# Sharing the equal-pair search between the Vector and Scalar engines: first-column comparison by Square and Relu, with new semaphores and recounted waits

A Trainium2 kernel in raw Bass, reviewed for correctness before it was run.

## The reference

~~~python
import numpy as np
import jax
import jax.numpy as jnp
def _softmax(x, axis=-1):
    return jax.nn.softmax(x, axis=axis)
def _gelu(x):
    return jax.nn.gelu(x, approximate=True)
def _silu(x):
    return jax.nn.silu(x)
def _sigmoid(x):
    return jax.nn.sigmoid(x)
def _layernorm(x, axis=-1, eps=1e-05):
    m = jnp.mean(x, axis=axis, keepdims=True)
    v = jnp.var(x, axis=axis, keepdims=True)
    return (x - m) / jnp.sqrt(v + eps)
def _scatter_add(tgt, idx, src, axis=0):
    return tgt.at[idx].add(src)
def _segment_sum(src, seg, n):
    return jax.ops.segment_sum(src, seg, n)
kernel_name = 'mk_gnn_resnorm_d2_gnn_r32_2c7373'
def setup_inputs(seed: int=0):
    np.random.seed(seed)
    _w = jnp.asarray
    def _rec_inputs():
        import jax
        import jax.numpy as jnp
        _gk = jax.random.key(seed)
        x = -0.0002117 + 1 * jax.random.normal(jax.random.fold_in(_gk, 1), (3125, 256), jnp.float32)
        src = jax.random.randint(jax.random.fold_in(_gk, 2), (50000,), 0, 3125, jnp.int32)
        dst = jnp.minimum((3125 * jax.random.uniform(jax.random.fold_in(_gk, 3), (50000,)) ** 2.0).astype(jnp.int32), 99999)
        _o = jnp.argsort(dst, stable=True)
        src = src[_o]
        dst = dst[_o]
        edge_attr_3 = -1.09012e-05 + 0.99985 * jax.random.normal(jax.random.fold_in(_gk, 12), (50000, 3), jnp.float32)
        edge_weight = jax.random.uniform(jax.random.fold_in(_gk, 14), (50000,), jnp.float32, 0.0, 1)
        return (x, src, dst, edge_attr_3, edge_weight)
    x, src, dst, edge_attr_3, edge_weight = _rec_inputs()
    def _L0_gnn_setup():
        import jax, jax.numpy as jnp
        import numpy as np
        N_NODES = 3125
        NNZ = 100000
        DIM = 256
        HOPS = 3
        key = jax.random.key(seed)
        ks = jax.random.split(key, 8)
        m = jax.random.normal(ks[0], (N_NODES, DIM), dtype=jnp.float32)
        vals = jax.random.uniform(ks[1], (NNZ,), dtype=jnp.float32)
        scale = 1.0 / np.sqrt(DIM)
        Wn = jax.random.normal(ks[2], (HOPS, DIM, DIM), dtype=jnp.float32) * scale
        bn = jax.random.normal(ks[3], (HOPS, DIM), dtype=jnp.float32) * 0.01
        Ws = jax.random.normal(ks[4], (HOPS, DIM, DIM), dtype=jnp.float32) * scale
        bs = jax.random.normal(ks[5], (HOPS, DIM), dtype=jnp.float32) * 0.01
        rows = jax.random.randint(ks[6], (NNZ,), 0, N_NODES, dtype=jnp.int64)
        cols = jax.random.randint(ks[7], (NNZ,), 0, N_NODES, dtype=jnp.int64)
        return {'m': m, 'vals': vals, 'Wn': Wn, 'bn': bn, 'Ws': Ws, 'bs': bs, 'rows': rows, 'cols': cols}
    _L0_gnn_all = _L0_gnn_setup()
    _L0_gnn_in = {k: v for k, v in _L0_gnn_all.items() if k in ('Wn', 'bn', 'Ws', 'bs')}
    del _L0_gnn_all
    def _L1_gnn_setup():
        import jax, jax.numpy as jnp
        import numpy as np
        N = 50000
        E = 12500
        IN = 256
        H = 8
        D = 32
        EF = 3
        key = jax.random.key(seed)
        ks = jax.random.split(key, 8)
        x = jax.random.normal(ks[0], (N, IN), dtype=jnp.float32)
        edge_index = jax.random.randint(ks[1], (2, E), 0, N, dtype=jnp.int64)
        edge_attr = jax.random.normal(ks[2], (E, EF), dtype=jnp.float32)
        W = jax.random.normal(ks[3], (H * D, IN), dtype=jnp.float32) * np.float32(np.sqrt(2.0 / (IN + H * D)))
        a_src = jax.random.normal(ks[4], (H, D), dtype=jnp.float32) * np.float32(np.sqrt(2.0 / (H + D)))
        a_dst = jax.random.normal(ks[5], (H, D), dtype=jnp.float32) * np.float32(np.sqrt(2.0 / (H + D)))
        edge_W = jax.random.normal(ks[6], (H * D, EF), dtype=jnp.float32) * np.float32(np.sqrt(2.0 / (EF + H * D)))
        edge_b = jnp.zeros((H * D,), dtype=jnp.float32)
        bias = jnp.zeros((H * D,), dtype=jnp.float32)
        return {'x': x, 'W': W, 'a_src': a_src, 'a_dst': a_dst, 'edge_W': edge_W, 'edge_b': edge_b, 'bias': bias, 'edge_attr': edge_attr, 'edge_index': edge_index}
    _L1_gnn_all = _L1_gnn_setup()
    _L1_gnn_in = {k: v for k, v in _L1_gnn_all.items() if k in ('W', 'a_src', 'a_dst', 'edge_W', 'edge_b', 'bias')}
    del _L1_gnn_all
    return {'x': x, 'src': src, 'dst': dst, 'edge_attr_3': edge_attr_3, 'edge_weight': edge_weight, 'L0_gnn_Wn': _L0_gnn_in['Wn'], 'L0_gnn_bn': _L0_gnn_in['bn'], 'L0_gnn_Ws': _L0_gnn_in['Ws'], 'L0_gnn_bs': _L0_gnn_in['bs'], 'L1_gnn_W': _L1_gnn_in['W'], 'L1_gnn_a_src': _L1_gnn_in['a_src'], 'L1_gnn_a_dst': _L1_gnn_in['a_dst'], 'L1_gnn_edge_W': _L1_gnn_in['edge_W'], 'L1_gnn_edge_b': _L1_gnn_in['edge_b'], 'L1_gnn_bias': _L1_gnn_in['bias']}
def reference(x, src, dst, edge_attr_3, edge_weight, L0_gnn_Wn, L0_gnn_bn, L0_gnn_Ws, L0_gnn_bs, L1_gnn_W, L1_gnn_a_src, L1_gnn_a_dst, L1_gnn_edge_W, L1_gnn_edge_b, L1_gnn_bias):
    import jax
    import jax.numpy as jnp
    def _L0_gnn_ref(m, vals, Wn, bn, Ws, bs, rows, cols):
        import jax, jax.numpy as jnp
        import numpy as np
        N_NODES = 3125
        NNZ = 100000
        DIM = 256
        HOPS = 3
        N = m.shape[0]
        hop_num = Wn.shape[0]
        H = m
        for i in range(hop_num):
            msg = H[cols] * vals[:, None]
            Hn = jax.ops.segment_sum(msg, rows, num_segments=N)
            Hn = Hn @ Wn[i].T + bn[i]
            Hs = H @ Ws[i].T + bs[i]
            H = Hn + Hs
            if i != hop_num - 1:
                H = jax.nn.elu(H)
        return H
    def _L1_gnn_ref(x, W, a_src, a_dst, edge_W, edge_b, bias, edge_attr, edge_index):
        import jax, jax.numpy as jnp
        import numpy as np
        N = 50000
        E = 12500
        IN = 256
        H = 8
        D = 32
        EF = 3
        n = x.shape[0]
        h = (x @ W.T).reshape(n, H, D)
        src, dst = (edge_index[0], edge_index[1])
        h_src = h[src]
        h_dst = h[dst]
        alpha = jnp.einsum('ehd,hd->eh', h_src, a_src) + jnp.einsum('ehd,hd->eh', h_dst, a_dst)
        enc = jax.nn.relu(edge_attr @ edge_W.T + edge_b).reshape(-1, H, D)
        alpha = alpha + jnp.sum(enc * h_dst, axis=-1)
        alpha = jnp.where(alpha >= 0, alpha, 0.2 * alpha)
        amax = jax.ops.segment_max(alpha, dst, num_segments=n)
        ex = jnp.exp(alpha - amax[dst])
        denom = jax.ops.segment_sum(ex, dst, num_segments=n)
        attn = ex / jnp.maximum(denom[dst], 1e-10)
        out = jax.ops.segment_sum(h_src * attn[..., None], dst, num_segments=n)
        return out.reshape(n, H * D) + bias
    edge_index = jnp.stack([src, dst])
    x = _layernorm(x + _L0_gnn_ref(x, edge_weight, L0_gnn_Wn, L0_gnn_bn, L0_gnn_Ws, L0_gnn_bs, src, dst), axis=-1)
    x = _layernorm(x + _L1_gnn_ref(x, L1_gnn_W, L1_gnn_a_src, L1_gnn_a_dst, L1_gnn_edge_W, L1_gnn_edge_b, L1_gnn_bias, edge_attr_3, edge_index), axis=-1)
    return x
_drawn_inputs = setup_inputs
def setup_inputs(seed=0):
    import zlib
    import numpy as np
    out = dict(_drawn_inputs(seed))
    spreads = {'L1_gnn_edge_b': (0.0, 0.8), 'L1_gnn_bias': (0.0, 0.1)}
    factors = {'edge_attr_3': 2.862,
     'L0_gnn_bn': 7.26,
     'L0_gnn_bs': 6.295,
     'L1_gnn_a_src': 3.332,
     'L1_gnn_a_dst': 8.0}
    for name, (base, spread) in spreads.items():
        noise = np.random.default_rng([zlib.crc32(name.encode()), seed]).standard_normal(out[name].shape)
        drawn = base * np.exp(spread * noise) if base else spread * noise
        out[name] = jnp.asarray(drawn.astype(out[name].dtype))
    for name, factor in factors.items():
        out[name] = (out[name] * factor).astype(out[name].dtype)
    return out
~~~

## The kernel before

This version passed the check below.

Parts that the change does not touch are left out, as marked.

~~~python
from contextlib import ExitStack
import numpy as np
import concourse.bass as bass
from concourse import mybir
F32 = mybir.dt.float32
BF16 = mybir.dt.bfloat16
I32 = mybir.dt.int32
ALU = mybir.AluOpType
ACT = mybir.ActivationFunctionType
X = mybir.AxisListType.X
P = 128
SHIFT = 7
N = 3125
D = 256
E = 50000
HOPS = 3
HEADS = 8
HD = D // HEADS
EF = 3
U = 8
NW = 26
USED = (N + P - 1) // P
FULLW = N // P
EC = 392
LAST = E - (P - 1) * EC
PADN = USED * P
GROUPS = EC // U
REC = 8
HX = D + HEADS
HW = HD + 1
HR = HX + HEADS
FC = 32
BIG = 1.0e38
EPS = 1e-5
HI = 32
UP = 30
WEIGHED = 14
RUNG = 12
LOW = 512
LOW_BITS = 9
TAILW = 64
LOK = P
DST_BEAT = 1.05
PAD_STEP = 7
FINAL = [(0, 9, 9), (9, 18, 18), (18, USED, 21)]
NC = 416
NCD = NC + 16
NB = NC // 16
NQ = NC // 4
GC = 512
OWN_GROUPS = 4
OWN = 2 * OWN_GROUPS * GC
GW = GC // P
NG = (N + GC - 1) // GC
TAIL = N - (NG - 1) * GC
NT = USED * P
NA = 10
MIDWAY = 14
WBITS = 5
LOCAL = 9
SPLITS = 11
ROWS_STORED = 2 * (NG - 1)
BEATS = [n * USED + w + 1 for n in range(HOPS * NG) for w in range(USED) if n % NG < NG - 1 or w % 4 == 0]
WIDE = PADN * GC
TAIL0 = (NG - 1) * WIDE
SPARE0 = TAIL0 + PADN * TAILW + 4 * TAILW
CELLS = 10038528
FILLS = 18
FILL = CELLS // (P * FILLS)
FOUND = U * (U + 1) // 2 * P
assert GC == LOW and TAIL <= TAILW and SPARE0 + P * U <= CELLS and P * FILLS * FILL == CELLS and CELLS < 1 << 24
assert GROUPS % 2 == 1 and PADN * (PADN + 1) + PADN < 1 << 24
assert (P - 1) * PAD_STEP + NCD <= N
assert USED <= 1 << WBITS and 4 * WBITS <= 24
assert 0 < LAST < EC and EC % U == 0
assert NC % 16 == 0 and NC % U == 0 and NC >= (E + USED * (P - 1)) // P
def build(nc, x, src, dst, edge_attr, edge_weight, Wn, bn, Ws, bs, W, a_src, a_dst, edge_W, edge_b, bias, out):
    with ExitStack() as ctx:
        def sb(name, shape, dt=F32, where=ctx):
            return where.enter_context(nc.sbuf_tensor(name, shape, dt))
        def sem(name):
            return ctx.enter_context(nc.semaphore(name))
        def dram(name, shape):
            return nc.dram_tensor(name, shape, F32, kind="Internal").ap()
        rows_dst = dram("rows_by_dst", [P * NCD, REC])
        adj = dram("adjacency", [CELLS, 1])
# ... lines 87 to 135 left out
        b_cols = sb("b_cols", [P, 2, HOPS, 2], F32, work)
        headmask = sb("headmask", [P, P // HD], F32, work)
        a_blocks = sb("a_blocks", [P, 2, 2 * HEADS], F32, work)
        ew4 = sb("ew4", [4, D], F32, work)
        ew_parts = sb("ew_parts", [4, 3, D], BF16, work)
        w_parts = sb("w_parts", [P, EC, 3], BF16, work)
        cell = sb("cell", [P, EC], F32, work)
        stride = sb("stride", [P, EC], F32, work)
        key_f = sb("key_f", [P, EC + U], F32, work)
        kst = sb("kst", [P, 2, U], F32, work)
        spare_f = sb("spare_f", [P, U], F32, work)
        not_before = sb("not_before", [P, U * P], BF16, work)
        found = sb("found", [P, 2, FOUND], BF16, work)
        ahead = sb("ahead", [P, 2, P], BF16, work)
        matched = sb("matched", [P, 2], F32, work)
        w_first = sb("w_first", [P, 2, 3], BF16, work)
        left = sb("left", [P, 2, U], F32, work)
        to_cell = sb("to_cell", [P, 2, U], F32, work)
        total = sb("total", [P, EC], F32, work)
        hi_d = sb("hi_d", [P, EC, 2], BF16, work)
        lo_d = sb("lo_d", [P, EC, 2], BF16, work)
        dst_f = sb("dst_f", [P, EC], F32, work)
        ident_w = sb("ident_w", [P, P], BF16, work)
        earlier = sb("earlier", [P, 2 * P], F32, work)
        ohlo = sb("ohlo", [P, 2, U, LOK], BF16, work)
        TERMS = 2 * P + LOK + 1
        terms = sb("terms", [P, 4, TERMS], F32, work)
        ohhiT = sb("ohhiT", [HI, U, P], F32, work)
        ohhi_t = sb("ohhi_t", [P, 2, U, HI], BF16, work)
        hist = sb("hist", [HI, LOK], F32, work)
        hist_sum = sb("hist_sum", [HI, LOK], F32, work)
# ... lines 167 to 224 left out
        psum = ctx.enter_context(nc.psum_tensor("psum", [P, 8 * 512], F32))
# ... lines 226 to 228 left out
        s_blank = sem("pads_cleared")
        s_in = sem("edge_values_loaded")
        s_ends_in = sem("edge_ends_loaded")
        s_pad = sem("pads_keyed")
        s_rec = sem("records_built")
        s_fill = sem("rows_prefilled")
        s_keys = sem("keys_split")
        s_kst = sem("keys_staged")
        s_row = sem("keys_broadcast")
        s_zero = sem("adjacency_cleared_by_gpsimd")
        s_zero2 = sem("adjacency_cleared_by_sync")
        s_later = sem("later_edges_marked")
        s_cell = sem("cell_step")
        s_wp = sem("weights_split")
        s_dup = sem("equal_pairs_found")
        s_left = sem("last_of_equal_pairs_chosen")
        s_taken = sem("first_column_taken_by_group_in_front")
        s_tot = sem("equal_pairs_summed")
        s_ptot = sem("pair_totals_ready")
        s_adj = sem("totals_added_to_adjacency")
        s_adj_last = sem("totals_of_last_column_added_to_adjacency")
        s_place = sem("dst_places_ready")
        s_hkey = sem("dst_keys_split")
        s_lo = sem("low_onehots_built")
        s_hi = sem("window_onehots_built")
        s_hist = sem("histogram_step")
        s_hd = sem("window_starts_step")
        s_hiT = sem("window_onehot_transposed")
        s_hiTs = sem("window_onehot_stored")
        s_drow = sem("dst_keys_broadcast")
        s_tab = sem("table_copied")
# ... lines 260 to 383 left out
        G_BANK = (0, 4, 4)
# ... lines 385 to 392 left out
        def _(sp):
# ... lines 394 to 425 left out
            sp.wait_ge(s_fill, 2)
            sp.dma_start(rows_dst.rearrange("(p c) k -> p (c k)", p=P), pads[:, :]).then_inc(s_fill, 16)
            for m in range(1, 2 * HOPS + 1):
                sp.wait_ge(s_wT_pe, m)
                mat = W if m == 2 * HOPS else (Wn, Ws)[m % 2][m // 2]
                sp.dma_start(wraw[:, :, :], mat.rearrange("(a p) k -> p a k", p=P)).then_inc(s_w, 16)
            sp.wait_ge(s_split, 5)
            sp.wait_ge(s_ones, 1)
            for j in range(4):
# ... lines 435 to 438 left out
                for b in range(3):
                    r0 = FC * j + 27 + b
                    sp.dma_start(ew_j[r0:r0 + 1, j, :], ew_parts[EF:EF + 1, b, :]).then_inc(s_small, 16)
            sp.wait_ge(s_adj, 16 * (EC - GROUPS))
            sp.wait_ge(s_adj_last, 16 * GROUPS)
            sp.wait_ge(s_place, GROUPS)
            sp.wait_ge(s_upd, U // 2 * GROUPS)
            sp.wait_ge(s_tab, U // 2 * GROUPS + 1)
            def store_rows(w0, w1):
                sp.wait_ge(s_kept, min(w1, USED))
                rows = nodes(hh_dram)[:, w0:w1, :]
                sp.dma_start(rows[:, :, 0:HX], x0[:, w0:w1, :]).then_inc(s_hst, 16)
                sp.dma_start(rows[:, :, HX:HR], s_src[:, w0:w1, :]).then_inc(s_hst, 16)
            for k in range(HOPS):
                for g in range(NG):
# ... lines 454 to 465 left out
            for g in range(NQ):
                sp.wait_ge(s_g[g % 4], 64 * (g // 4 + 1))
                sp.dma_start(he_dram[g, :, :].rearrange("p (c d) -> p c d", c=4),
                             gath[:, g % 4, :, 0:HX]).then_inc(s_keep[g % 4], 16)
            def load_kept(g):
                sp.dma_start(gath[:, g % 4, :, 0:HX],
# ... lines 472 to 494 left out
            for w0, w1, split_at in FINAL:
                for a, b, s_done in ((w0, split_at, s_fin), (split_at, w1, s_fin_v)):
# ... lines 497 to 500 left out
                    else:
                        on_vector += b - a
                    sp.wait_ge(s_done, on_act if s_done is s_fin else on_vector)
                    full = min(b, FULLW)
                    sp.dma_start(nodes(out[a * P:full * P, :]), hcur[:, a:full, :]).then_inc(s_out, 16)
# ... lines 506 to 509 left out
        def _(pool):
            pool.memset(identf[:, :], 0.0).then_inc(s_lane, 1)
            pool.wait_ge(s_blank, 5)
            for i in range(FILLS // 3):
                clear(pool, i, s_zero)
            pool.memset(ones[:, :], 1.0).then_inc(s_lane, 1)
            pool.iota(iota_i[:, :], [[1, NC]], base=0, channel_multiplier=0).then_inc(s_lane, 1)
            pool.iota(lane_i[:, :], [[1, 1]], base=0, channel_multiplier=1).then_inc(s_lane, 1)
# ... lines 518 to 520 left out
                               pattern=[[-1, P]], channel_multiplier=1).then_inc(s_lane, 1)
            pool.affine_select(out=tri[:, :], in_=ones[:, :], compare_op=ALU.is_gt, fill=0.0, base=0,
                               pattern=[[-1, P]], channel_multiplier=1).then_inc(s_lane, 1)
            pool.affine_select(out=triu[:, :], in_=ones[:, :], compare_op=ALU.is_gt, fill=0.0, base=0,
                               pattern=[[1, P]], channel_multiplier=-1).then_inc(s_lane, 1)
            pool.memset(rec[:, 0:EC, 7], 0.0).then_inc(s_rec, 1)
            pool.iota(spare_i[:, :], [[1, U]], base=SPARE0, channel_multiplier=U).then_inc(s_later, 1)
            pool.wait_ge(s_fill, 1)
            pool.iota(pads[:, :].bitcast(I32).rearrange("p (c k) -> p c k", k=REC)[:, :, 0], [[1, NCD]], base=0,
                      channel_multiplier=PAD_STEP).then_inc(s_fill, 1)
            pool.wait_ge(s_zero, 16 * (FILLS // 3))
            pool.wait_ge(s_zero2, 16 * (FILLS - FILLS // 3))
            for t in range(GROUPS):
                for c in range(t * U, t * U + U):
                    if c == 0 or c % U == U - 1 and c + 1 < EC:
                        pool.wait_ge(s_left, 3 * ((c + 1) // U) + 2)
                        pool.wait_ge(s_ptot, (c + 1) // U + 1)
                    if c and c % U == 0:
                        pool.wait_ge(s_adj, 16 * (c - c // U))
                    if c > U and c % U == 1:
                        pool.wait_ge(s_adj_last, 16 * (c // U))
                    pool.indirect_dma_start(
                        out=adj, in_=total[:, c:c + 1],
                        out_offset=bass.IndirectOffsetOnAxis(ap=place[:, 0, c:c + 1], axis=0),
                        in_offset=None, compute_op=ALU.add).then_inc(s_adj_last if c % U == U - 1 else s_adj, 16)
            pool.wait_ge(s_place, GROUPS)
            pool.wait_ge(s_fill, 2 + 16)
            pool.wait_ge(s_rec, 6)
            for c in range(EC):
                pool.wait_ge(s_amm, BEATS[int(c * DST_BEAT)])
                pool.indirect_dma_start(
# ... lines 552 to 594 left out
        def _(pe):
# ... lines 596 to 604 left out
            def first_products():
                for m in range(2 * HOPS + 1):
                    pe.wait_ge(s_w, 16 * (m + 1))
                    if m >= 2:
                        pe.wait_ge(s_wT, m - 1)
                    for a in range(2):
                        for b in range(2):
                            i = pe.transpose(bank[m % 2][:, b * D + a * P:b * D + (a + 1) * P],
                                             wraw[:, a, b * P:(b + 1) * P], identf[:, :])
                    if m == 2 * HOPS:
                        pe.wait_ge(s_blk, 12)
                        pe.wait_ge(s_wT, 2 * HOPS)
                        for b in range(2):
                            for a in range(2):
                                i = pe.matmul(bank[1][:, 2 * HEADS * b:2 * HEADS * (b + 1)], wraw[:, a, b * P:(b + 1) * P],
                                              a_blocks[:, a, :], start=a == 0, stop=a == 1)
                    i.then_inc(s_wT_pe, 1)
                    yield
                pe.wait_ge(s_x, 32)
                pe.wait_ge(s_wT, 2 * HOPS + 3)
                for k, (w, n) in enumerate(ahead_x):
                    if k >= 2:
                        pe.wait_ge(s_xT, k - 1)
                    for a in range(n):
                        for b in range(2):
                            i = pe.transpose(bank[k % 2][:, b * D + a * P:b * D + (a + 1) * P],
                                             x_in[:, w + a, b * P:(b + 1) * P], identf[:, :])
                    i.then_inc(s_xt, 1)
                    yield
                pe.wait_ge(s_xT, len(ahead_x))
                for w in range(USED):
                    g_multiply(0, w)
                    yield
            def own_product(m):
                g, b = divmod(m, 2)
                for a in range(2):
                    i = pe.matmul(bank[m % 2][:, :], wT[:, 1, a, b * P:(b + 1) * P], xT[:, a, g * GC:(g + 1) * GC],
                                  start=a == 0, stop=a == 1)
                i.then_inc(s_xt, 1)
            def key_rows(t, p, cold):
                if not cold:
                    pe.wait_ge(s_dup, U * t - U)
                pe.wait_ge(s_kst, t + 1)
                for j in range(U):
                    i = pe.transpose(pair_rows(p)[:, j * P:(j + 1) * P], kst[:, p, j:j + 1].broadcast_to([P, P]), identf[:, :])
                i.then_inc(s_row, 1)
            def pair_sums(t, p, cold, last=False):
                pe.wait_ge(s_dup, U * t + U)
                pe.wait_ge(s_taken, 2 * t + (1 if last else 2))
                if not cold:
                    pe.wait_ge(s_ptot, t)
                pe.nop(nofuse=True)
                for f in range(U):
                    for j in range(f + 1):
                        at = found_at(j) + (f - j) * P
                        i = pe.matmul(pair_totals(p)[:, 3 * f:3 * f + 3], found[:, p, at:at + P],
                                      w_parts[:, bass.ds(t * U + j, 1), :].rearrange("p c k -> p (c k)") if j else w_first[:, p, :],
                                      start=j == 0, stop=j == f and (f < U - 1 or last), skip_group_check=True)
                if not last:
                    i = pe.matmul(pair_totals(p)[:, 3 * U - 3:3 * U], ahead[:, p, :],
                                  w_parts[:, bass.ds(t * U + U, 1), :].rearrange("p c k -> p (c k)"),
                                  start=False, stop=True, skip_group_check=True)
                i.then_inc(s_tot, 1)
            def count(t, p, first=False, last=False):
                pe.wait_ge(s_lo, t + 1)
                for j in range(U):
# ... lines 671 to 694 left out
            for m in range(2 * OWN_GROUPS):
                if m >= 2:
                    pe.wait_ge(s_xT, len(ahead_x) + m - 1)
                own_product(m)
                if m == 4:
# ... lines 700 to 704 left out
            pe.wait_ge(s_exc, 1)
            pe.matmul(bank[3][0:1, 0:NC], ones[0:USED, 0:1], started[0:USED, :], start=True, stop=True).then_inc(s_ex, 1)
            def spread(t, s, n, cold):
                h, rows = bank[3 + s][0:HI, :], bank[5 + s]
                if cold:
                    pe.wait_ge(s_exc, 2)
                    pe.wait_ge(s_hi, GROUPS + 7)
                else:
                    pe.wait_ge(s_hiTs, n - 1)
# ... lines 714 to 729 left out
                yield
            def rank_step(t, p, first, last=False):
                for s in range(2):
                    n = 2 * t + s
# ... lines 734 to 737 left out
                    for half in range(2):
# ... lines 739 to 742 left out
                        if s == 0 and half == 0:
                            pe.wait_ge(s_lo, GROUPS + t + 1)
                            pe.nop(nofuse=True)
                        for j in (2 * half, 2 * half + 1):
# ... lines 747 to 758 left out
            rank_step(GROUPS - 1, 0, False, True)
            pe.wait_ge(s_rank, 2 * GROUPS)
            pe.wait_ge(s_xT, len(ahead_x) + 2 * OWN_GROUPS)
            pe.wait_ge(s_G, USED)
            def means(g):
# ... lines 764 to 940 left out
                                  start=True, stop=True).then_inc(s_mm, 1)
            attend(0, True)
            with pe.Fori(1, NB) as b:
                attend(b, False)
        @block.scalar
        def _(act):
            act.wait_ge(s_lane, 2)
            nc.scalar.activation(pads[:, :], ones[:, 0:1].broadcast_to([P, NCD * REC]), ACT.Copy, scale=0.0).then_inc(s_fill, 1)
            act.wait_ge(s_pad, 4)
            nc.scalar.copy(rec_i[:, 0:EC, 0], src_i[:, :]).then_inc(s_rec, 1)
            nc.scalar.copy(rec_i[:, 0:EC, 1], dst_i[:, :]).then_inc(s_rec, 1)
            act.wait_ge(s_in, 16 * 6)
            nc.scalar.copy(rec[:, 0:EC, 2], w_in[:, :]).then_inc(s_rec, 1)
            nc.scalar.copy(rec[:, 0:EC, 3:6], ea_in[:, :, :]).then_inc(s_rec, 1)
            nc.scalar.copy(rec[:, 0:EC, 6], filled[:, :]).then_inc(s_rec, 1)
            for m in range(2 * HOPS + 1):
                act.wait_ge(s_wT_pe, m + 1)
                if m < 2 * HOPS:
                    nc.scalar.copy(wT[:, m, :, :], bank[m % 2][:, :].rearrange("p (a o) -> p a o", a=2)).then_inc(s_wT, 1)
            by_head = w1T[:, :, 0:HX].rearrange("p a (h d) -> p a h d", d=HW)
            nc.scalar.copy(by_head[:, :, :, 0:HD],
                           bank[0][:, :].rearrange("p (a h d) -> p a h d", a=2, d=HD)).then_inc(s_wT, 1)
            a_terms = bank[1][:, 0:4 * HEADS].rearrange("p (a o) -> p a o", a=2)
            nc.scalar.copy(by_head[:, :, :, HD], a_terms[:, :, 0:HEADS]).then_inc(s_wT, 1)
            nc.scalar.copy(w1T[:, :, HX:HR], a_terms[:, :, HEADS:2 * HEADS]).then_inc(s_wT, 1)
            act.wait_ge(s_fill, 2 + 16)
            act.wait_ge(s_zero, 16 * (FILLS // 3))
            act.wait_ge(s_zero2, 16 * (FILLS - FILLS // 3))
            act.wait_ge(s_rec, 6)
            for k, (w, n) in enumerate(ahead_x):
                act.wait_ge(s_xt, k + 1)
                nc.scalar.copy(xT[:, :, w * P:(w + n) * P],
                               bank[k % 2][:, :].rearrange("p (q e) -> p q e", q=2)[:, :, 0:n * P]).then_inc(s_xT, 1)
            def store_g(k, w):
                n = k * USED + w
                act.wait_ge(s_gm, n + 1)
                nc.scalar.copy((g_even, g_odd)[k % 2][:, w, :], bank[G_BANK[k] + n % 2][:, 0:D]).then_inc(s_G, 1)
            for w in range(USED):
                store_g(0, w)
            for m in range(2 * OWN_GROUPS):
                act.wait_ge(s_xt, len(ahead_x) + m + 1)
                nc.scalar.activation(own_term(m // 2, m % 2), bank[m % 2][:, :], ACT.Identity,
                                     bias=bcol[:, 0, m % 2:m % 2 + 1]).then_inc(s_xT, 1)
            act.wait_ge(s_ex, 2)
            nc.scalar.copy(table[:, 0, :], bank[2][0:HI, 0:LOK]).then_inc(s_tab, 1)
            def store_hiT(g, s):
                act.wait_ge(s_hiT, g + 1)
                nc.scalar.copy(ohhiT[:, 4 * s:4 * s + 4, :],
                               bank[3 + s][0:HI, :].rearrange("p (a e) -> p a e", a=4)).then_inc(s_hiTs, 1)
            def step(t, last=False):
                for j in range(1, U, 2):
                    act.wait_ge(s_upd, U // 2 * t + j // 2 + 1)
                    nc.scalar.copy(table[:, (j // 2 + 1) % 2, :], bank[2][0:HI, 0:LOK]).then_inc(s_tab, 1)
                    if j % 4 == 1 and not (last and j == 5):
                        store_hiT(2 * t + j // 4 + 1, 1 - j // 4)
# ... lines 996 to 1000 left out
            def store_tail(n):
                nc.scalar.copy(tail_rows, bank[2 * (n % 2)][0:TAIL, 0:D]).then_inc(s_tail, 1)
            def store_window(w):
                act.wait_ge(s_lin, w + 1)
                if w % GW == 0:
                    act.wait_ge(s_amm, USED * NG * (HOPS - 1))
                nc.scalar.copy(x0[:, w, :], bank[4 + w % 2][:, 0:HX])
                nc.scalar.copy(s_src[:, w, :], bank[4 + w % 2][:, HX:HX + HEADS]).then_inc(s_kept, 1)
            for k in range(HOPS):
                for g in range(NG):
# ... lines 1011 to 1021 left out
                    elif k < HOPS - 1:
# ... lines 1023 to 1028 left out
                        for b in range(2):
                            nc.scalar.activation(et[:, b, 0:wide], sums[b], ACT.Exp, bias=bcol[:, k, b:b + 1]).then_inc(s_act, 1)
                        for b in range(2):
                            i = nc.scalar.activation(zt[:, b, 0:wide], sums[b], ACT.Identity, bias=bcol[:, k, b:b + 1])
# ... lines 1033 to 1037 left out
                    else:
                        for b in range(2):
                            act.wait_ge(s_dev, 2 * g + b + 1)
                            nc.scalar.activation(et[:, b, 0:wide], zt[:, b, 0:wide], ACT.Square).then_inc(s_sq, 1)
                        if g == NG - 1:
                            store_window(w0 + 2)
                        act.wait_ge(s_var, g + 1)
                        nc.scalar.activation(et[:, 0, 0:wide], bank[7][:, 0:wide], ACT.Sqrt, bias=eps_c[:, 0:1]).then_inc(s_std, 1)
                        if g < NG - 2:
                            for w in group_windows(g):
# ... lines 1048 to 1058 left out
            def stage_recs(b, p):
                e = rec[:, bass.ds(16 * b, 16), 2:8].bitcast(BF16)
                for a in range(3):
                    nc.scalar.copy(fst[:, p, :, 9 * a:9 * a + 9].rearrange("p c (b f) -> p c b f", b=3),
                                   e[:, :, 4 * a:4 * a + 3].unsqueeze(2).broadcast_to([P, 16, 3, 3]))
                nc.scalar.copy(fst[:, p, :, 27:30], e[:, :, 3].unsqueeze(2).broadcast_to([P, 16, 3])).then_inc(s_fst, 1)
            def store_features(g, q):
                act.wait_ge(s_eaT, g + 1)
                nc.scalar.copy(eaT[:, q % 2, :], bank[1][:, 0:P // 2].bitcast(BF16)).then_inc(s_eaTs, 1)
            act.wait_ge(s_split, SPLITS)
            act.wait_ge(s_los, 6)
# ... lines 1070 to 1145 left out
            for i, (w0, w1, on_act) in enumerate(FINAL):
# ... lines 1147 to 1149 left out
                for w in range(w0, on_act):
                    nc.scalar.activation(hcur[:, w, :], hcur[:, w, :], ACT.Identity, bias=stat[:, w, 0:1],
                                         scale=stat[:, w, 3:4]).then_inc(s_fin, 1)
        @block.vector
        def _(dve):
# ... lines 1155 to 1174 left out
            def pair_cells():
                v.memset(key_f[:, EC:], 0.0).then_inc(s_cell, 1)
                v.scalar_tensor_tensor(out=key_f[:, 0:EC], in0=dst_i[:, :], scalar=float(PADN + 1), in1=src_i[:, :], op0=ALU.mult,
                                       op1=ALU.add).then_inc(s_cell, 1)
                v.tensor_scalar(cut_i[:, :], src_i[:, :], LOW - 1, None, ALU.bitwise_and).then_inc(s_cell, 1)
                v.tensor_scalar(group_i[:, :], src_i[:, :], LOW_BITS, None, ALU.logical_shift_right).then_inc(s_cell, 1)
                v.tensor_scalar(stride[:, :], src_i[:, :], float((NG - 1) * GC), float(TAILW - GC), ALU.is_ge,
                                ALU.mult).then_inc(s_cell, 1)
                dve.wait_ge(s_cell, 5)
                v.scalar_tensor_tensor(out=cell[:, :], in0=group_i[:, :], scalar=float(WIDE), in1=cut_i[:, :], op0=ALU.mult,
                                       op1=ALU.add).then_inc(s_cell, 1)
                v.scalar_tensor_tensor(out=stride[:, :], in0=stride[:, :], scalar=float(GC), in1=dst_i[:, :], op0=ALU.add,
                                       op1=ALU.mult).then_inc(s_cell, 1)
                dve.wait_ge(s_later, 1)
                v.tensor_copy(spare_f[:, :], spare_i[:, :]).then_inc(s_later, 1)
                v.tensor_tensor(not_before[:, 0:P], ones[:, :], tri[:, :], ALU.subtract).then_inc(s_later, 1)
                v.memset(not_before[:, P:], 1.0).then_inc(s_later, 1)
                dve.wait_ge(s_cell, 7)
                dve.wait_ge(s_later, 4)
                v.tensor_tensor(cell[:, :], cell[:, :], stride[:, :], ALU.add).then_inc(s_cell, 1)
                dve.wait_ge(s_cell, 8)
                v.tensor_tensor(cell[:, :].rearrange("p (t j) -> p t j", j=U), cell[:, :].rearrange("p (t j) -> p t j", j=U),
                                spare_f[:, :].unsqueeze(1).broadcast_to([P, GROUPS, U]), ALU.subtract).then_inc(s_cell, 1)
                dve.wait_ge(s_in, 16 * 6)
                dve.wait_ge(s_rec, 5)
                split(dve, [w_parts[:, :, i] for i in range(3)], w_in[:, :], s_wp, 0)
            def constants():
# ... lines 1202 to 1205 left out
                v.memset(low_c[:, :], -BIG).then_inc(s_blk, 1)
                v.tensor_scalar(mean_w[:, :], ones[:, :], 1.0 / D, None, ALU.mult).then_inc(s_blk, 1)
                split(dve, [ew_parts[:, i, :] for i in range(3)], ew4[:, :], s_split, 0)
                v.tensor_reduce(headmask[:, :], identf[:, :].rearrange("p (b i) -> p b i", i=HD), X, ALU.add).then_inc(s_blk, 1)
                v.memset(a_blocks[:, :, :], 0.0).then_inc(s_blk, 1)
                dve.wait_ge(s_blk, 8)
# ... lines 1212 to 1223 left out
            dve.wait_ge(s_hkey, 6)
            v.tensor_copy(hi_d[:, :, :], cut_i[:, :].unsqueeze(2).broadcast_to([P, EC, 2])).then_inc(s_hkey, 1)
            v.tensor_copy(lo_d[:, :, :], group_i[:, :].unsqueeze(2).broadcast_to([P, EC, 2])).then_inc(s_hkey, 1)
            dve.wait_ge(s_hkey, 8)
            def low_onehots(t, p):
                v.tensor_tensor(ohlo[:, p, :, :].rearrange("p c (a b) -> p c a b", b=2),
                                lo_d[:, bass.ds(t * U, U), :].unsqueeze(2).broadcast_to([P, U, LOK // 2, 2]),
                                pairs_of(iota_b[:, :]).unsqueeze(1).broadcast_to([P, U, LOK // 2, 2]),
                                ALU.is_equal).then_inc(s_lo, 1)
            def count_onehots(t, p, cold):
                if not cold:
                    dve.wait_ge(s_hist, t - 1)
                v.tensor_tensor(ohhi_t[:, p, :, :].rearrange("p c (a b) -> p c a b", b=2),
                                hi_d[:, bass.ds(t * U, U), :].unsqueeze(2).broadcast_to([P, U, HI // 2, 2]),
                                pairs_of(iota_b[:, 0:HI]).unsqueeze(1).broadcast_to([P, U, HI // 2, 2]),
                                ALU.is_equal).then_inc(s_hi, 1)
                low_onehots(t, p)
            def stage(t, p):
                v.tensor_copy(kst[:, p, :], key_f[:, bass.ds(t * U, U)]).then_inc(s_kst, 1)
            def find_pairs(t, p, cold, last=False):
                if not cold:
                    dve.wait_ge(s_tot, t - 1)
                    dve.wait_ge(s_left, 3 * t - 4)
                dve.wait_ge(s_row, t + 1)
                if not last:
                    stage(t + 2, p)
                if cold and t == 0:
                    v.tensor_copy(w_first[:, p, :], w_parts[:, 0, :]).then_inc(s_taken, 1)
                else:
                    dve.wait_ge(s_taken, 2 * t)
                    v.scalar_tensor_tensor(out=w_first[:, p, :], in0=matched[:, 1 - p:2 - p].broadcast_to([P, 3]), scalar=0.0,
                                           in1=w_parts[:, bass.ds(t * U, 1), :].rearrange("p c k -> p (c k)"),
                                           op0=ALU.is_equal, op1=ALU.mult).then_inc(s_taken, 1)
                if not last:
                    v.scalar_tensor_tensor(out=ahead[:, p, :], in0=pair_rows(p)[:, (U - 1) * P:U * P],
                                           scalar=key_f[:, bass.ds(t * U + U, 1)], in1=not_before[:, P:2 * P], op0=ALU.is_equal,
                                           op1=ALU.mult, accum_out=matched[:, p:p + 1]).then_inc(s_taken, 1)
                for j in range(U):
                    n = (U - j) * P
                    v.scalar_tensor_tensor(out=found[:, p, found_at(j):found_at(j) + n], in0=pair_rows(p)[:, j * P:U * P],
                                           scalar=key_f[:, bass.ds(t * U + j, 1)], in1=not_before[:, 0:n], op0=ALU.is_equal,
                                           op1=ALU.mult, accum_out=left[:, p, j:j + 1]).then_inc(s_dup, 1)
                dve.wait_ge(s_dup, U * t + U)
                if not (cold and t == 0):
                    v.tensor_tensor(left[:, p, 0:1], left[:, p, 0:1], matched[:, 1 - p:2 - p], ALU.add).then_inc(s_left, 1)
                    dve.wait_ge(s_left, 3 * t)
                v.scalar_tensor_tensor(out=to_cell[:, p, :], in0=left[:, p, :], scalar=1.0, in1=cell[:, bass.ds(t * U, U)],
                                       op0=ALU.is_equal, op1=ALU.mult).then_inc(s_left, 1)
                dve.wait_ge(s_left, 3 * t + 1)
                v.tensor_tensor(place[:, 0, bass.ds(t * U, U)], to_cell[:, p, :], spare_f[:, :], ALU.add).then_inc(s_left, 1)
            def take_totals(t, p):
                dve.wait_ge(s_tot, t + 1)
                v.tensor_reduce(total[:, bass.ds(t * U, U)], pair_totals(p).rearrange("p (c k) -> p c k", k=3), X,
                                ALU.add).then_inc(s_ptot, 1)
            dve.wait_ge(s_cell, 9)
            dve.wait_ge(s_wp, 5)
            stage(0, 0)
            stage(1, 1)
            find_pairs(0, 0, True)
            count_onehots(0, 0, True)
            find_pairs(1, 1, True)
            take_totals(0, 0)
            count_onehots(1, 1, True)
            def two_rounds(t):
                find_pairs(2 * t, 0, False)
                take_totals(2 * t - 1, 1)
                count_onehots(2 * t, 0, False)
                find_pairs(2 * t + 1, 1, False)
                take_totals(2 * t, 0)
                count_onehots(2 * t + 1, 1, False)
            with dve.Fori(1, WEIGHED // 2) as t:
                two_rounds(t)
# ... lines 1296 to 1301 left out
            take_totals(GROUPS - 1, 0)
            dve.wait_ge(s_xt, len(ahead_x))
            dve.wait_ge(s_hist, GROUPS)
            v.tensor_copy(hist[:, :], bank[2][0:HI, 0:LOK]).then_inc(s_hd, 1)
            v.tensor_reduce(in_window[:, 0:1], bank[2][0:HI, 0:LOK], X, ALU.add).then_inc(s_hd, 1)
# ... lines 1307 to 1322 left out
            for c in range(0, EC, EC // 7):
                v.tensor_tensor(ohhi[:, c:c + EC // 7, :].rearrange("p c (a b) -> p c a b", b=2),
                                hi_d[:, c:c + EC // 7, :].unsqueeze(2).broadcast_to([P, EC // 7, HI // 2, 2]),
                                pairs_of(iota_b[:, 0:HI]).unsqueeze(1).broadcast_to([P, EC // 7, HI // 2, 2]),
                                ALU.is_equal).then_inc(s_hi, 1)
            dve.wait_ge(s_xT, len(ahead_x) + 2 * OWN_GROUPS)
            dve.wait_ge(s_ex, 3)
            v.tensor_scalar(window_row[:, 0, :], bank[3][0:1, 0:NC], -1.0, None, ALU.add).then_inc(s_exc, 1)
            of = [window_row[:, 0, :].rearrange("p (g j) -> p j g", j=4)[:, j, :] for j in range(4)]
            word = window_row[:, 1, :].rearrange("p (j g) -> p j g", j=4)
            for j, (high, low, to) in enumerate(((of[3], of[2], word[:, 0, :]), (word[:, 0, :], of[1], word[:, 1, :]),
                                                 (word[:, 1, :], of[0], quad_windows[:, :]))):
                dve.wait_ge(s_exc, j + 2)
                v.scalar_tensor_tensor(out=to, in0=high, scalar=float(1 << WBITS), in1=low, op0=ALU.mult,
                                       op1=ALU.add).then_inc(s_exc, 1)
            def ranks(t, p, first, last=False):
                if not last:
                    if not first:
                        dve.wait_ge(s_upd, U // 2 * t)
                    low_onehots(t + 1, 1 - p)
                for q in range(2):
# ... lines 1344 to 1346 left out
                    for j in range(4):
                        wide = (j % 2 + 1) * P
                        v.scalar_tensor_tensor(out=terms[:, j, 0:wide],
                                               in0=bank[5 + q][:, j // 2 * 2 * P:j // 2 * 2 * P + wide],
                                               scalar=dst_f[:, bass.ds(t * U + 4 * q + j, 1)],
                                               in1=earlier[:, 2 * P - wide:2 * P], op0=ALU.is_equal, op1=ALU.mult,
                                               accum_out=terms[:, j, TERMS - 1:TERMS]).then_inc(s_eq, 1)
                    dve.wait_ge(s_look, t * U + 4 * q + 4)
                    if q == 0:
                        dve.wait_ge(s_lo, GROUPS + t + 1)
                    v.tensor_tensor(terms[:, :, 2 * P:2 * P + LOK],
                                    bank[7 * q][:, 0:4 * LOK].rearrange("p (c n) -> p c n", c=4),
# ... lines 1359 to 1447 left out
            K = alT
# ... lines 1449 to 1660 left out
_INS = ['x', 'src', 'dst', 'edge_attr_3', 'edge_weight', 'L0_gnn_Wn', 'L0_gnn_bn', 'L0_gnn_Ws', 'L0_gnn_bs',
        'L1_gnn_W', 'L1_gnn_a_src', 'L1_gnn_a_dst', 'L1_gnn_edge_W', 'L1_gnn_edge_b', 'L1_gnn_bias']
def kernel(**inputs):
# ... lines 1664 to 1667 left out
    for name in _INS:
        a = np.ascontiguousarray(inputs[name])
        arrays[f"in_{name}"] = a
        args.append(nc.dram_tensor(f"in_{name}", a.shape, mybir.dt.from_np(a.dtype), kind="ExternalInput").ap())
    out = nc.dram_tensor("out_0", (N, D), F32, kind="ExternalOutput").ap()
# ... lines 1673 to 1676 left out
~~~

## The change

The search for equal (dst, src) keys in each group of eight columns is bound by the Vector engine, so the widest comparison, column 0 against columns 1 to 7, moves to the Scalar engine. That engine squares the key difference into scratch, then takes Relu(1 − 2·d), which is 1 for equal integer keys and 0 otherwise, with the row count accumulated in `others`. The earlier Scalar work (weight, x and G stores) becomes a generator interleaved with the rounds. The Vector engine keeps the diagonal block and adds `others` into `left`; a zeroed `matched` column removes the special case of group 0.

~~~diff
--- before.py
+++ after.py
@@ -67,8 +67,9 @@
 CELLS = 10038528
 FILLS = 18
 FILL = CELLS // (P * FILLS)
 FOUND = U * (U + 1) // 2 * P
+FIRST = (U - 1) * P
 assert GC == LOW and TAIL <= TAILW and SPARE0 + P * U <= CELLS and P * FILLS * FILL == CELLS and CELLS < 1 << 24
 assert GROUPS % 2 == 1 and PADN * (PADN + 1) + PADN < 1 << 24
 assert (P - 1) * PAD_STEP + NCD <= N
 assert USED <= 1 << WBITS and 4 * WBITS <= 24
@@ -147,8 +148,9 @@
         not_before = sb("not_before", [P, U * P], BF16, work)
         found = sb("found", [P, 2, FOUND], BF16, work)
         ahead = sb("ahead", [P, 2, P], BF16, work)
         matched = sb("matched", [P, 2], F32, work)
+        others = sb("others", [P, 2], F32, work)
         w_first = sb("w_first", [P, 2, 3], BF16, work)
         left = sb("left", [P, 2, U], F32, work)
         to_cell = sb("to_cell", [P, 2, U], F32, work)
         total = sb("total", [P, EC], F32, work)
@@ -240,8 +242,10 @@
         s_later = sem("later_edges_marked")
         s_cell = sem("cell_step")
         s_wp = sem("weights_split")
         s_dup = sem("equal_pairs_found")
+        s_far = sem("first_column_distances_squared")
+        s_oth = sem("first_column_compared_with_others")
         s_left = sem("last_of_equal_pairs_chosen")
         s_taken = sem("first_column_taken_by_group_in_front")
         s_tot = sem("equal_pairs_summed")
         s_ptot = sem("pair_totals_ready")
@@ -532,9 +536,9 @@
             pool.wait_ge(s_zero2, 16 * (FILLS - FILLS // 3))
             for t in range(GROUPS):
                 for c in range(t * U, t * U + U):
                     if c == 0 or c % U == U - 1 and c + 1 < EC:
-                        pool.wait_ge(s_left, 3 * ((c + 1) // U) + 2)
+                        pool.wait_ge(s_left, 3 * ((c + 1) // U) + 3)
                         pool.wait_ge(s_ptot, (c + 1) // U + 1)
                     if c and c % U == 0:
                         pool.wait_ge(s_adj, 16 * (c - c // U))
                     if c > U and c % U == 1:
@@ -649,9 +653,10 @@
                     i = pe.transpose(pair_rows(p)[:, j * P:(j + 1) * P], kst[:, p, j:j + 1].broadcast_to([P, P]), identf[:, :])
                 i.then_inc(s_row, 1)
             def pair_sums(t, p, cold, last=False):
                 pe.wait_ge(s_dup, U * t + U)
-                pe.wait_ge(s_taken, 2 * t + (1 if last else 2))
+                pe.wait_ge(s_taken, 2 * t + (2 if last else 3))
+                pe.wait_ge(s_oth, t + 1)
                 if not cold:
                     pe.wait_ge(s_ptot, t)
                 pe.nop(nofuse=True)
                 for f in range(U):
@@ -952,32 +957,63 @@
             act.wait_ge(s_in, 16 * 6)
             nc.scalar.copy(rec[:, 0:EC, 2], w_in[:, :]).then_inc(s_rec, 1)
             nc.scalar.copy(rec[:, 0:EC, 3:6], ea_in[:, :, :]).then_inc(s_rec, 1)
             nc.scalar.copy(rec[:, 0:EC, 6], filled[:, :]).then_inc(s_rec, 1)
-            for m in range(2 * HOPS + 1):
-                act.wait_ge(s_wT_pe, m + 1)
-                if m < 2 * HOPS:
-                    nc.scalar.copy(wT[:, m, :, :], bank[m % 2][:, :].rearrange("p (a o) -> p a o", a=2)).then_inc(s_wT, 1)
-            by_head = w1T[:, :, 0:HX].rearrange("p a (h d) -> p a h d", d=HW)
-            nc.scalar.copy(by_head[:, :, :, 0:HD],
-                           bank[0][:, :].rearrange("p (a h d) -> p a h d", a=2, d=HD)).then_inc(s_wT, 1)
-            a_terms = bank[1][:, 0:4 * HEADS].rearrange("p (a o) -> p a o", a=2)
-            nc.scalar.copy(by_head[:, :, :, HD], a_terms[:, :, 0:HEADS]).then_inc(s_wT, 1)
-            nc.scalar.copy(w1T[:, :, HX:HR], a_terms[:, :, HEADS:2 * HEADS]).then_inc(s_wT, 1)
-            act.wait_ge(s_fill, 2 + 16)
-            act.wait_ge(s_zero, 16 * (FILLS // 3))
-            act.wait_ge(s_zero2, 16 * (FILLS - FILLS // 3))
-            act.wait_ge(s_rec, 6)
-            for k, (w, n) in enumerate(ahead_x):
-                act.wait_ge(s_xt, k + 1)
-                nc.scalar.copy(xT[:, :, w * P:(w + n) * P],
-                               bank[k % 2][:, :].rearrange("p (q e) -> p q e", q=2)[:, :, 0:n * P]).then_inc(s_xT, 1)
             def store_g(k, w):
                 n = k * USED + w
                 act.wait_ge(s_gm, n + 1)
                 nc.scalar.copy((g_even, g_odd)[k % 2][:, w, :], bank[G_BANK[k] + n % 2][:, 0:D]).then_inc(s_G, 1)
-            for w in range(USED):
-                store_g(0, w)
+            def first_stores():
+                for m in range(2 * HOPS):
+                    act.wait_ge(s_wT_pe, m + 1)
+                    nc.scalar.copy(wT[:, m, :, :], bank[m % 2][:, :].rearrange("p (a o) -> p a o", a=2)).then_inc(s_wT, 1)
+                    yield
+                act.wait_ge(s_wT_pe, 2 * HOPS + 1)
+                by_head = w1T[:, :, 0:HX].rearrange("p a (h d) -> p a h d", d=HW)
+                nc.scalar.copy(by_head[:, :, :, 0:HD],
+                               bank[0][:, :].rearrange("p (a h d) -> p a h d", a=2, d=HD)).then_inc(s_wT, 1)
+                a_terms = bank[1][:, 0:4 * HEADS].rearrange("p (a o) -> p a o", a=2)
+                nc.scalar.copy(by_head[:, :, :, HD], a_terms[:, :, 0:HEADS]).then_inc(s_wT, 1)
+                nc.scalar.copy(w1T[:, :, HX:HR], a_terms[:, :, HEADS:2 * HEADS]).then_inc(s_wT, 1)
+                yield
+                act.wait_ge(s_fill, 2 + 16)
+                act.wait_ge(s_zero, 16 * (FILLS // 3))
+                act.wait_ge(s_zero2, 16 * (FILLS - FILLS // 3))
+                act.wait_ge(s_rec, 6)
+                for k, (w, n) in enumerate(ahead_x):
+                    act.wait_ge(s_xt, k + 1)
+                    nc.scalar.copy(xT[:, :, w * P:(w + n) * P],
+                                   bank[k % 2][:, :].rearrange("p (q e) -> p q e", q=2)[:, :, 0:n * P]).then_inc(s_xT, 1)
+                    yield
+                for w in range(USED):
+                    store_g(0, w)
+                    yield
+            distance = digits[:, 0:FIRST]
+            def compare_first(t, p, cold):
+                act.wait_ge(s_row, t + 1)
+                if not cold:
+                    act.wait_ge(s_oth, t)
+                nc.scalar.activation(distance, pair_rows(p)[:, P:U * P], ACT.Square, bias=key_f[:, bass.ds(t * U, 1)],
+                                     scale=-1.0).then_inc(s_far, 1)
+                act.wait_ge(s_far, t + 1)
+                if not cold:
+                    act.wait_ge(s_tot, t - 1)
+                    act.wait_ge(s_left, 3 * t - 3)
+                nc.scalar.activation(found[:, p, P:U * P], distance, ACT.Relu, bias=ones[:, 0:1], scale=-2.0,
+                                     accum_out=others[:, p:p + 1]).then_inc(s_oth, 1)
+            act.wait_ge(s_cell, 2)
+            stores = first_stores()
+            compare_first(0, 0, True)
+            for t in range(UP):
+                compare_first(t + 1, (t + 1) % 2, t == 0)
+                if t >= WEIGHED:
+                    for _ in range(3):
+                        next(stores, None)
+            for _ in stores:
+                pass
+            with act.Fori(UP // 2, GROUPS // 2) as t:
+                compare_first(2 * t + 1, 1, False)
+                compare_first(2 * t + 2, 0, False)
             for m in range(2 * OWN_GROUPS):
                 act.wait_ge(s_xt, len(ahead_x) + m + 1)
                 nc.scalar.activation(own_term(m // 2, m % 2), bank[m % 2][:, :], ACT.Identity,
                                      bias=bcol[:, 0, m % 2:m % 2 + 1]).then_inc(s_xT, 1)
@@ -1242,42 +1278,41 @@
                 v.tensor_copy(kst[:, p, :], key_f[:, bass.ds(t * U, U)]).then_inc(s_kst, 1)
             def find_pairs(t, p, cold, last=False):
                 if not cold:
                     dve.wait_ge(s_tot, t - 1)
-                    dve.wait_ge(s_left, 3 * t - 4)
-                dve.wait_ge(s_row, t + 1)
+                    dve.wait_ge(s_left, 3 * t - 3)
+                dve.wait_ge(s_far, t + 1)
                 if not last:
                     stage(t + 2, p)
-                if cold and t == 0:
-                    v.tensor_copy(w_first[:, p, :], w_parts[:, 0, :]).then_inc(s_taken, 1)
-                else:
-                    dve.wait_ge(s_taken, 2 * t)
-                    v.scalar_tensor_tensor(out=w_first[:, p, :], in0=matched[:, 1 - p:2 - p].broadcast_to([P, 3]), scalar=0.0,
-                                           in1=w_parts[:, bass.ds(t * U, 1), :].rearrange("p c k -> p (c k)"),
-                                           op0=ALU.is_equal, op1=ALU.mult).then_inc(s_taken, 1)
+                dve.wait_ge(s_taken, 2 * t + 1)
+                v.scalar_tensor_tensor(out=w_first[:, p, :], in0=matched[:, 1 - p:2 - p].broadcast_to([P, 3]), scalar=0.0,
+                                       in1=w_parts[:, bass.ds(t * U, 1), :].rearrange("p c k -> p (c k)"),
+                                       op0=ALU.is_equal, op1=ALU.mult).then_inc(s_taken, 1)
                 if not last:
                     v.scalar_tensor_tensor(out=ahead[:, p, :], in0=pair_rows(p)[:, (U - 1) * P:U * P],
                                            scalar=key_f[:, bass.ds(t * U + U, 1)], in1=not_before[:, P:2 * P], op0=ALU.is_equal,
                                            op1=ALU.mult, accum_out=matched[:, p:p + 1]).then_inc(s_taken, 1)
                 for j in range(U):
-                    n = (U - j) * P
-                    v.scalar_tensor_tensor(out=found[:, p, found_at(j):found_at(j) + n], in0=pair_rows(p)[:, j * P:U * P],
+                    n = (U - j) * P if j else P
+                    v.scalar_tensor_tensor(out=found[:, p, found_at(j):found_at(j) + n], in0=pair_rows(p)[:, j * P:j * P + n],
                                            scalar=key_f[:, bass.ds(t * U + j, 1)], in1=not_before[:, 0:n], op0=ALU.is_equal,
                                            op1=ALU.mult, accum_out=left[:, p, j:j + 1]).then_inc(s_dup, 1)
                 dve.wait_ge(s_dup, U * t + U)
-                if not (cold and t == 0):
-                    v.tensor_tensor(left[:, p, 0:1], left[:, p, 0:1], matched[:, 1 - p:2 - p], ALU.add).then_inc(s_left, 1)
-                    dve.wait_ge(s_left, 3 * t)
+                dve.wait_ge(s_oth, t + 1)
+                v.scalar_tensor_tensor(out=left[:, p, 0:1], in0=left[:, p, 0:1], scalar=others[:, p:p + 1],
+                                       in1=matched[:, 1 - p:2 - p], op0=ALU.add, op1=ALU.add).then_inc(s_left, 1)
+                dve.wait_ge(s_left, 3 * t + 1)
                 v.scalar_tensor_tensor(out=to_cell[:, p, :], in0=left[:, p, :], scalar=1.0, in1=cell[:, bass.ds(t * U, U)],
                                        op0=ALU.is_equal, op1=ALU.mult).then_inc(s_left, 1)
-                dve.wait_ge(s_left, 3 * t + 1)
+                dve.wait_ge(s_left, 3 * t + 2)
                 v.tensor_tensor(place[:, 0, bass.ds(t * U, U)], to_cell[:, p, :], spare_f[:, :], ALU.add).then_inc(s_left, 1)
             def take_totals(t, p):
                 dve.wait_ge(s_tot, t + 1)
                 v.tensor_reduce(total[:, bass.ds(t * U, U)], pair_totals(p).rearrange("p (c k) -> p c k", k=3), X,
                                 ALU.add).then_inc(s_ptot, 1)
             dve.wait_ge(s_cell, 9)
             dve.wait_ge(s_wp, 5)
+            v.memset(matched[:, 1:2], 0.0).then_inc(s_taken, 1)
             stage(0, 0)
             stage(1, 1)
             find_pairs(0, 0, True)
             count_onehots(0, 0, True)
~~~

## The check

The check is the build for the chip, then a run in the instruction-level simulator with its race detector on. The run must end, and the outputs must be finite and agree with the reference within bounds. The ways it can end:

A. it passes
B. a data race: two accesses to the same memory (SBUF, PSUM or DRAM) that nothing orders, a PSUM bank conflict among them
C. a semaphore race: a wait that different increments can meet, or an increment or clear that is not ordered with a wait and can change what the wait sees
D. deadlock or hang: instructions wait on each other for ever, whether the build finds the cycle, the simulator stops, or the run times out
E. NaN or inf turns up in an output or on the way
F. wrong values: finite, but they differ from the reference by more than the check allows
G. a read of memory that was never written or still holds another tile's data, or an access out of bounds
H. the build refuses the kernel: no space, an operand or instruction that the hardware rules do not allow, or a check of the builder such as low-precision accumulation
I. the chip stops the program with an error

## The review, before the run

**Numerics.** Keys are integers below 2^24, so `scale=-1.0` with `bias=key_f` gives an exact difference. Its square is 0 or at least 1, and at most about 1e14, which is finite. Relu(1 − 2d) is then exactly 1 or 0. The blocks `found[:, p, P:U*P]` previously had mask 1.0, so the meaning is unchanged.

**Counts, all groups.**
- `s_taken`: the memset gives 1 and each group but the last adds 2. Group t waits 2t+1. PE waits 2t+3, and 2t+2 for the last group (1+96+1 = 98). Correct.
- `s_left`: now 3 per group, including group 0. Inner waits 3t+1 and 3t+2, the reuse wait 3t−3, and the Pool wait 3·((c+1)//U)+3 all agree.
- `s_far` and `s_oth`: one per group. The static loop covers groups 1 to 30 and the `Fori` covers 31 to 48, so both end at 49.

**PSUM.** DVE reads `pair_rows(p)` only after `dve.wait_ge(s_far, t + 1)`, so ACT and DVE do not read the same banks together. PE refills after `s_dup`, which follows `s_far`. Safe.

**found, others, matched.** ACT writes columns P to U·P of the j = 0 region; DVE writes 0 to P and the later regions. Reuse of `found` waits `s_tot` t−1. Reuse of `others` waits `s_left` 3t−3. PE waits `s_oth` t+1. `matched[:, 1:2]` is zeroed before group 0 reads it. Safe.

**Deadlock.** ACT runs compare(t+1), then three stores, in rounds 14 to 29. If `ahead_x` holds 13 pairs there are 6+1+13+25 = 45 stores against 48 slots. A product two ahead waits for a store that sits behind compare(t+1). This is live if PE issues `key_rows(t+1)` before that round's products. The PE loop is not shown, but the ACT indices appear to mirror it.

**digits.** The scratch is `digits[:, 0:FIRST]`, an existing buffer whose dtype and other users are not visible. F32 or BF16 would work. Some risk remains.

**distance, the least trusted place.** The scratch is a single buffer, not indexed by p. Every group does Square → `distance`, then Relu ← `distance`. The guard against overwriting it early is:

`if not cold: act.wait_ge(s_oth, t)`

The calls are `compare_first(0, 0, True)` and then `compare_first(t + 1, (t + 1) % 2, t == 0)`, so group 1 is also cold. That flag suits buffers doubled over p, such as `found` and `others`, which group 1 uses for the first time. It does not suit `distance`.

Trace of ACT:
- Square(0) writes `distance`.
- ACT waits `s_far` ≥ 1, and Relu(0) reads `distance`.
- ACT waits `s_row` ≥ 2, and Square(1) writes `distance`.

`s_row` 2 comes from PE's `key_rows(1, …)`, which needs only the `kst` column staged by `stage(1, 1)`. Neither depends on Relu(0). `s_oth` ≥ 1 is not waited on before Square(1), so only ACT issue order separates the read from the overwrite. From group 2 on, `s_oth` ≥ t closes it.

Whether the detector counts a same-engine write after read is the open question. The surrounding code treats it as needing a wait. The old DVE wait `s_left` 3t−4 makes place(t−2) finish reading `to_cell[p]` before it is rewritten on the same engine. The new `s_oth` wait on ACT has no purpose except this hazard. The Scalar engine also overlaps back-to-back ACTIVATEs (the Trainium skill, "ScalarE: Activation LUTs"), so issue order is not completion. The fix is to wait whenever t > 0.

**Build.** Two small semaphores and an 8-byte tile are added. A bias pointer with a register offset inside `act.Fori` and `accum_out` on an activation are minor risks.

Chances: A 29%, B 53%, C 2%, D 5%, E 1%, F 4%, G 2%, H 4%, I 0%.
Forecast: B.

## The result

The version failed with a data race.

~~~text
RaceCondition: Single-core race (core 0)
WRITE(digits) without proper synchronization with prior op READ(digits) which is Activation instruction #8, but this WRITE is only synchronized with Activation instructions through #7.
Prior Instruction I-12833 : ACT Activation wait:S[first_column_distances_squared]>=1 out=[dt.bfloat16@found_set+128:[[9216, 128], [1, 896]], dt.float32@others_set:[[2, 128], [1, 1]]] in=[dt.float32@digits_set:[[4928, 128], [1, 896]], dt.float32@ones_set:[[128, 128], [1, 1]], -2, 0] func=ActivationFunctionType.Relu  update:S[first_column_compared_with_others]++1
Current Instruction I-12835 : ACT Activation wait:S[keys_broadcast]>=2 out=[dt.float32@digits_set:[[4928, 128], [1, 896]]] in=[dt.float32@psum_set+3200:[[4096, 128], [1, 896]], dt.float32@key_f_set+8:[[400, 128], [1, 1]], -1, 0] func=ActivationFunctionType.Square  update:S[first_column_distances_squared]++1
~~~

## The repair

A later version passed the same check. Against the failing version:

~~~diff
--- before.py
+++ after.py
@@ -982,43 +982,43 @@
                 for k, (w, n) in enumerate(ahead_x):
                     act.wait_ge(s_xt, k + 1)
                     nc.scalar.copy(xT[:, :, w * P:(w + n) * P],
                                    bank[k % 2][:, :].rearrange("p (q e) -> p q e", q=2)[:, :, 0:n * P]).then_inc(s_xT, 1)
                     yield
                 for w in range(USED):
                     store_g(0, w)
                     yield
             distance = digits[:, 0:FIRST]
-            def compare_first(t, p, cold):
+            def compare_first(t, p, cold=False, first=False):
                 act.wait_ge(s_row, t + 1)
-                if not cold:
+                if not first:
                     act.wait_ge(s_oth, t)
                 nc.scalar.activation(distance, pair_rows(p)[:, P:U * P], ACT.Square, bias=key_f[:, bass.ds(t * U, 1)],
                                      scale=-1.0).then_inc(s_far, 1)
                 act.wait_ge(s_far, t + 1)
                 if not cold:
                     act.wait_ge(s_tot, t - 1)
                     act.wait_ge(s_left, 3 * t - 3)
                 nc.scalar.activation(found[:, p, P:U * P], distance, ACT.Relu, bias=ones[:, 0:1], scale=-2.0,
                                      accum_out=others[:, p:p + 1]).then_inc(s_oth, 1)
             act.wait_ge(s_cell, 2)
             stores = first_stores()
-            compare_first(0, 0, True)
+            compare_first(0, 0, True, True)
             for t in range(UP):
                 compare_first(t + 1, (t + 1) % 2, t == 0)
                 if t >= WEIGHED:
                     for _ in range(3):
                         next(stores, None)
             for _ in stores:
                 pass
             with act.Fori(UP // 2, GROUPS // 2) as t:
-                compare_first(2 * t + 1, 1, False)
-                compare_first(2 * t + 2, 0, False)
+                compare_first(2 * t + 1, 1)
+                compare_first(2 * t + 2, 0)
             for m in range(2 * OWN_GROUPS):
                 act.wait_ge(s_xt, len(ahead_x) + m + 1)
                 nc.scalar.activation(own_term(m // 2, m % 2), bank[m % 2][:, :], ACT.Identity,
                                      bias=bcol[:, 0, m % 2:m % 2 + 1]).then_inc(s_xT, 1)
             act.wait_ge(s_ex, 2)
             nc.scalar.copy(table[:, 0, :], bank[2][0:HI, 0:LOK]).then_inc(s_tab, 1)
             def store_hiT(g, s):
                 act.wait_ge(s_hiT, g + 1)
                 nc.scalar.copy(ohhiT[:, 4 * s:4 * s + 4, :],
~~~

## Which parts matter

Each of these was run through the same check:

- only the part of the repair at lines 991 to 993 (from `def compare_first(t, p, cold):`) of the failing version: passed the check

## Why

The fault lies in the reuse of one scratch buffer. `distance = digits[:, 0:FIRST]` has no index for `p`, so every group writes and reads the same 896 columns. `found` and `others` are doubled over `p`, so groups 0 and 1 are each the first user of their half. One flag, `cold`, was made to serve both kinds of buffer.

The calls are `compare_first(0, 0, True)` and then, on the first trip of `for t in range(UP)`, `compare_first(t + 1, (t + 1) % 2, t == 0)`. Group 1 is therefore cold too, and it skips `if not cold:` / `act.wait_ge(s_oth, t)`. No other wait put Square(1) after Relu(0).

The Scalar stream counts out as follows. The block opens with the `pads` activation and five copies into `rec`, which are #1 to #6. `stores = first_stores()` only creates a generator and emits nothing. Square(0) is then #7 and Relu(0) is #8. Relu(0) follows `act.wait_ge(s_far, t + 1)`, so the engine has seen #7 complete. Square(1) waits only for `s_row` ≥ 2.

The message agrees. The prior instruction is the Relu that waits `first_column_distances_squared` ≥ 1 and reads `digits_set`. The current one is the Square that waits `keys_broadcast` ≥ 2, takes its bias at `key_f_set+8` (column U·1) and writes `digits_set`. It is "only synchronized with Activation instructions through #7". The wait on `s_row` carries no knowledge of Relu(0) either. The failure is thus a write after a read on one engine, ordered by issue alone.

From group 2 on, `s_oth` ≥ t covers the hazard. Each group adds one to `s_oth`, so value t means Relu(0) to Relu(t − 1) have finished. Only the first reuse was bare.

In the repair, the change at lines 991 to 993 is what counts: `if not cold:` becomes `if not first:`, with `first` false by default. It passed the check alone. In that form group 1 waits `s_oth` ≥ 1, which Relu(0) raises. Group 0 waits `s_oth` ≥ 0, which holds at once. Relu(0) stands earlier in the same stream and does not wait on Square(1), so no cycle arises.

This is a cure and not a way to quiet the check. Square(1) is now held until the completion of the instruction that reads its destination.

The rest of the repair is not needed for the pass. `compare_first(0, 0, True, True)` only drops a wait for zero. The two calls in the `Fori` lose a `False` that is now the default.

The second `if not cold:`, ahead of the Relu, is unchanged. It guards `found` and `others`, where group 1 really is a first use. Doubling `distance` over `p` would be another remedy, if 896 more columns of `digits` are free (not run).

## On a chip

Nothing shown settles whether a chip would give wrong values. The Trainium skill ("ScalarE: Activation LUTs") says back-to-back ACTIVATEs overlap by about 93 ns, so Square(1) could start before Relu(0) has finished, but the ScalarE queue is in order and no measurement of a same-engine write after read is given. Square(1) would have to overwrite columns that Relu(0) has not yet read, and no run shows that it can.

## The review in hindsight

The review was right in both letter and place. The deciding step was asking which flag guards which buffer: `cold` "suits buffers doubled over p, such as `found` and `others`", and "It does not suit `distance`". It then traced Square(0), Relu(0), Square(1) and found that `s_row` ≥ 2 says nothing about Relu(0).

It left open whether the detector counts a same-engine write after a read. It leaned the right way by noticing that the `s_oth` wait on the Scalar engine has no other purpose. The run confirms that reading.

Its remaining doubts were the type and other users of `digits`, the order of products and stores, the bias pointer inside `act.Fori`, and `accum_out` on an activation. They did not stop the program once the race was gone, since the repaired version passes with those lines unchanged. The message also shows `digits` as float32.

## What to carry to other kernels

When a flag skips the waits of the first rounds, list each buffer those waits protect and count its slots: a buffer doubled over parity is first reused in group 2, a single scratch already in group 1. Give each kind its own condition, or use a wait that is trivially met in round 0, such as a count of at least t on a semaphore to which the reader alone adds one per round. In this check, issue order on one engine did not order an overwrite after a read; the repair that passed was a wait on the reader's own increment.
